# A change to a kernel

A Trainium2 kernel in raw Bass. Each change is traced through the code before it is run; then its result is given, and at the end why.

## The inputs

From the reference program:

~~~python
kernel_name = 'mk_perceiver_d2_seqx_r8_e969d4'
~~~

The reference program's inputs, by name, type and shape:

~~~text
x: float32 [16, 64, 256]
ctx_512: float32 [16, 128, 64]
L0_xattn_Wq: float32 [2048, 256]
L0_xattn_w_kc_q: float32 [16, 128, 192]
L0_xattn_w_kc_kv: float32 [16, 128, 64]
L0_xattn_W_qr: float32 [16, 192, 64]
L0_xattn_W_kr: float32 [16, 64, 64]
L0_xattn_Wo: float32 [256, 2048]
L0_attn_Wq: float32 [256, 256]
L0_attn_Wk: float32 [256, 256]
L0_attn_Wv: float32 [256, 256]
L0_attn_Wo: float32 [256, 256]
L0_ffn_SU_ug: float32 [256]
L0_ffn_SU_dp: float32 [1024]
L0_ffn_Wscale_ug: float32 [2048]
L0_ffn_Wscale_dp: float32 [256]
L0_ffn_W_up: float32 [1024, 256]
L0_ffn_W_gate: float32 [1024, 256]
L0_ffn_W_down: float32 [256, 1024]
L1_xattn_Wq: float32 [256, 256]
L1_xattn_Wkv_expand: float32 [512, 64]
L1_xattn_Wout: float32 [256, 256]
L1_attn_W_qkv: float32 [8192, 256]
L1_attn_W_z: float32 [4096, 256]
L1_attn_W_a: float32 [32, 256]
L1_attn_W_b: float32 [32, 256]
L1_attn_conv_w: float32 [8192, 4]
L1_attn_A_log: float32 [32]
L1_attn_dt_bias: float32 [32]
L1_attn_norm_w: float32 [128]
L1_attn_W_out: float32 [256, 4096]
L1_ffn_gate_w: float32 [32, 256]
L1_ffn_Wg: float32 [32, 96, 256]
L1_ffn_Wu: float32 [32, 96, 256]
L1_ffn_Wd: float32 [32, 256, 96]
~~~

## The kernel

This version passes the check below. Parts that the changes do not touch are left out, as marked.

~~~python
import numpy as np
import concourse.bass as bass
from concourse import mybir
from contextlib import ExitStack
F32 = mybir.dt.float32
ALU = mybir.AluOpType
ACT = mybir.ActivationFunctionType
AX = mybir.AxisListType
P = 128
B, S, D = 16, 64, 256
TILES = B * S // P
DC = D // P
# ... lines 13 to 19 left out
HK, HV, DK = 16, 32, 128
# ... lines 21 to 26 left out
def shape_constants():
    cols, at = [], {}
# ... lines 29 to 32 left out
        at[name] = (sum(c.shape[1] for c in cols), a.shape[1])
# ... lines 34 to 40 left out
    put("ident", i == j)
# ... lines 42 to 69 left out
def build(nc, d, out):
    root = ExitStack()
    with root:
# ... lines 73 to 99 left out
        PS = root.enter_context(nc.psum_tensor("PS", [P, 8, 512], F32))
        def C(name, rows=P):
            o, n = CONST_AT[name]
            return con[0:rows, o:o + n]
# ... lines 104 to 108 left out
        b1 = sb(mid, "b1", [P, 4, 2048])
# ... lines 110 to 117 left out
        phase1(nc, d, sb, semaphores, C, over, X, HT, PS, con, carrier, bn, mv, ve, rstd, hn, kvr, kvT, ctT, TTd, W2, weights, early, b1, q)
        phase2(nc, d, sb, semaphores, C, over, each, X, HT, PS, carrier, bn, mv, ve, rstd, hn, kvr, kvT, ctT, TTd, W2, weights, early, yA, acc, th, b1, q)
# ... lines 120 to 123 left out
def phase1(nc, d, sb, semaphores, C, over, X, HT, PS, con, carrier, bn, mv, ve, rstd, hn, kvr, kvT, ctT, TTd, W2, weights, early, b1, q):
# ... lines 125 to 127 left out
    with ExitStack() as ctx:
        aw, xw, xkv, ug, dn, wsd, su, sud = weights
        cxT, cxr = (b1[:, k, :].rearrange("p (b l) -> p b l", l=L) for k in range(2))
        cx, cr = (b1[:, 2, k * 1024:(k + 1) * 1024].rearrange("p (b c) -> p b c", c=DCTX) for k in range(2))
        wsu = b1[:, 3, :]
# ... lines 133 to 152 left out
        with nc.Block() as block:
            @block.sync
            def _(sp):
# ... lines 156 to 167 left out
                def load_queries():
# ... lines 169 to 172 left out
                    for t in range(4):
                        for r in range(2):
                            sp.dma_start(b1[64 * r:64 * r + DCTX, t, :].rearrange("p (b n) -> p b n", b=2)[:, :, 0:512],
# ... lines 176 to 209 left out
                for r in (slice(0, DCTX), slice(DCTX, 2 * DCTX)):
# ... lines 211 to 229 left out
            def _(pe):
                def turn(t):
# ... lines 232 to 234 left out
                    for c in range(DC):
                        mm = pe.transpose(PS[:, TILE_BANK[t], c * P:(c + 1) * P], hn[:, t % 4, c * P:(c + 1) * P], C("ident"))
# ... lines 237 to 246 left out
                def fold_pair(u):
# ... lines 248 to 250 left out
                    for t in range(3):
                        for r in range(2):
                            rows = slice(64 * r, 64 * r + R0)
# ... lines 254 to 271 left out
                def keys(u, f):
# ... lines 273 to 275 left out
                    for t in range(3):
                        for c in range(2):
                            for r in range(2):
                                rows = slice(64 * r, 64 * r + 64)
# ... lines 280 to 304 left out
            def _(a):
                def keep_hT(t):
                    a.wait_ge(s["turned"], t + 1)
                    a.activation(HT[:, :, t * P:(t + 1) * P], PS[:, TILE_BANK[t], 0:D].rearrange("p (c n) -> p c n", c=DC),
                                 ACT.Copy).then_inc(s["hT"], 1)
                def folded(h):
                    u, p = h // 2, h % 2
                    a.wait_ge(s["cf"], h + 1)
                    a.activation(cw[:, u % 2, :, :].rearrange("p k (t r n) -> p k t r n", t=3, r=2)[:, :, :, p, :],
                                 PS[:, 0, 0:DC * CQ].rearrange("p (k t n) -> p k t n", k=DC, t=3), ACT.Copy).then_inc(s["cs"], 1)
                def folded_pair(u):
                    a.wait_ge(s["wf"], u + 1)
                    a.activation(mw[:, u % 2, :, :], PS[:, 1, 0:3 * DCTX].rearrange("p (t n) -> p t n", t=3), ACT.Copy).then_inc(s["ms"], 1)
                    a.activation(W2[:, u, :], PS[:, 1, D:2 * D], ACT.Copy).then_inc(s["ws"], 1)
                def swap(u, f):
# ... lines 320 to 323 left out
                    for to, of in ((0, 32), (32, 0), (64, 96), (96, 64)):
                        y = a.activation(sw[to:to + 32, f, :], x[of:of + 32, :], ACT.Copy)
                    y.then_inc(s[f"sw{f}"], 1)
                def keep_keys(u, f):
# ... lines 328 to 330 left out
                    a.activation(tts[:, f, :].rearrange("p (b r s) -> p r b s", b=4, r=2),
                                 PS[:, qbank(f, 0):qbank(f, 0) + 2, 0:256].rearrange("p r (b s) -> p r b s", b=4), ACT.Copy).then_inc(s[f"ts{f}"], 1)
# ... lines 333 to 364 left out
            def _(v):
# ... lines 366 to 417 left out
                def butterfly(k):
                    flat = dn[:, :, :].rearrange("p c n -> p (c n)")
                    src, dst = ((flat, b1[:, 0, :]), (b1[:, 0, :], b1[:, 1, :]), (b1[:, 1, :], flat))[k]
# ... lines 421 to 438 left out
                v.wait_ge(s["cons"], 16)
                for u in range(PAIRS0):
                    rope(u, 0)
                    if 1 <= u <= 6:
                        latent(u - 1)
                    rope(u, 1)
                    if 4 <= u <= 6:
                        butterfly(u - 4)
def phase2(nc, d, sb, semaphores, C, over, each, X, HT, PS, carrier, bn, mv, ve, rstd, hn, kvr, kvT, ctT, TTd, W2, weights, early, yA, acc, th, b1, q):
    SLOTS = 4
    PER_SLOT = ("tt sc sm ex nr nn tp pt cx ct qk vm q vv kb av ot "
                "out res stats root turned hT fh fhs ug th fy")
    with ExitStack() as ctx:
        aw, xw, xkv, ug, dn, wsd, su, sud = weights
        b2 = sb(ctx, "b2", [P, SLOTS, 2048])
        hT = sb(ctx, "hT", [P, SLOTS, DC, P])
        qT = sb(ctx, "qT", [P, SLOTS, DC, P])
        oT = sb(ctx, "oT", [P, SLOTS, DC, P])
        vb = sb(ctx, "vb", [P, SLOTS, 2 * PAIRS, 2, HD])
        mx = sb(ctx, "mx", [P, SLOTS, 16])
        rs = sb(ctx, "rs", [P, SLOTS, 16])
        s = semaphores(ctx, "f_pe f_act vzero w_pj w_tap w_conv w_th w_y "
                       + " ".join(f"{n}{p}" for n in PER_SLOT.split() for p in range(SLOTS)), "p2_")
        ctx.callback(lambda: nc.clear_and_free_semaphores(list(q.values())))
        def at(t):
            return t % SLOTS, t // SLOTS
        def queries(p, b):
            return b1[:, p, b * 1024:b * 1024 + 512].rearrange("p (g n) -> p g n", n=P)
        def probs_x(p, b):
            return b2[:, p, b * 1024:(b + 1) * 1024].rearrange("p (g l) -> p g l", l=L)
        def probs_xT(p, b):
            return b1[:, p, b * 1024:(b + 1) * 1024].rearrange("p (g h s) -> p g h s", h=2, s=S)
        def ctxT(p):
            return b2[:, p, 0:1024].rearrange("p (g n) -> p g n", n=P)
        def keys(p):
            return b1[:, p, 0:1024].rearrange("p (q h s) -> p q h s", q=4, s=S)
        def column(g):
            return g % 4 // 2 * 4 + g // 4 * 2 + g % 2
        def probs(p):
            return b2[:, p, 0:1024].rearrange("p (h s) -> p h s", s=S)
        def probsT(p):
            return b2[:, p, 1024:2048].rearrange("p (g n) -> p g n", n=P)
        def bank(p, k):
            return PS[:, 2 * p + k, :]
        def both(p):
            return PS[:, 2 * p:2 * p + 2, :].rearrange("p k n -> p (k n)")
        def chunks(ap):
            return ap.rearrange("p (c n) -> p c n", c=DC)
        TURN_BANK = (1, 0, 1, 0)
        wk, wv, wz, wc, wo, nw, wab, al, dtb = early
        with nc.Block() as block:
            @block.sync
            def _(sp):
                def load(t):
                    p, n = at(t)
                    if t == SLOTS:
                        sp.wait_ge(q["st1"], H0 * 16)
                    sp.wait_ge(s[f"sc{p}"], n * 4)
                    for r in range(2):
                        sp.dma_start(b1[64 * r:64 * r + DCTX, p, :].rearrange("p (b n) -> p b n", b=2)[:, :, 0:512],
                                     TTd[:, 2 * t:2 * t + 2, 8 * r:8 * r + 8, :].rearrange("p b h s -> p b (h s)")).then_inc(s[f"tt{p}"], 16)
                load(4); load(5); load(6); load(7)
            @block.tensor
            def _(pe):
                def fold_down():
                    for k in range(4):
                        mm = pe.matmul(PS[:, 4 + k, :], C("had"), dn[:, 2 * k:2 * k + 2, :], start=True, stop=True)
                    mm.then_inc(s["f_pe"], 1)
                def score_x(t, b):
                    p, n = at(t)
                    if b == 0:
                        if n:
                            pe.wait_ge(s[f"tt{p}"], n * 32)
                        else:
                            pe.wait_ge(q[f"tl{p}"], 32)
                        if n:
                            pe.wait_ge(s[f"hT{p}"], n * 4)
                        elif p >= 2:
                            pe.wait_ge(s["f_act"], 1)
                    else:
                        pe.wait_ge(s[f"sm{p}"], n * 10 + 2)
                    for g in range(H0 // 4):
                        for r in range(2):
                            rows = slice(64 * r, 64 * r + DCTX)
                            mm = pe.matmul(PS[:, 2 * p + r, g * L:(g + 1) * L], queries(p, b)[rows, g, :],
                                           kvT[rows, 2 * t + b, :], start=True, stop=True)
                    mm.then_inc(s[f"sc{p}"], 1)
                def turn_x(t, b):
                    p, n = at(t)
                    pe.wait_ge(s[f"nn{p}"], n * 4 + b + 1)
                    if b == 0:
                        pe.wait_ge(s[f"sm{p}"], n * 10 + 4)
                    else:
                        pe.wait_ge(s[f"pt{p}"], n * 4 + 1)
                    for g in range(H0 // 2):
                        mm = pe.transpose(PS[:, 2 * p + g // 4, (g % 4) * P:(g % 4 + 1) * P], probs_x(p, b)[:, g, :], C("ident"))
                    mm.then_inc(s[f"tp{p}"], 1)
                def context(t):
                    p, n = at(t)
                    pe.wait_ge(s[f"pt{p}"], n * 4 + 2)
                    for b in range(2):
                        for h in range(2):
                            mm = pe.matmul(PS[64 * h:64 * h + DCTX, 2 * p + b, :], kvr[:, 2 * t + b, :], probs_xT(p, b)[:, :, h, :],
                                           start=True, stop=True)
                        mm.then_inc(s[f"cx{p}"], 1)
                def out_x(t):
                    p, n = at(t)
                    pe.wait_ge(s[f"ct{p}"], n * 2 + 2)
                    for g in range(H0 // 2):
                        mm = pe.matmul(PS[:, 2 * p, 0:D], ctxT(p)[:, g, :], W2[:, g, :], start=(g == 0), stop=(g == H0 // 2 - 1))
                    mm.then_inc(s[f"out{p}"], 1)
                def turn(t, q):
                    p, n = at(t)
                    pe.wait_ge(s[f"stats{p}"], (n * 4 + q) * 4 + 4)
                    for c in range(DC):
                        mm = pe.transpose(PS[:, 2 * p + TURN_BANK[q], c * P:(c + 1) * P], hn[:, p, c * P:(c + 1) * P], C("ident"))
                    mm.then_inc(s[f"turned{p}"], 1)
                def project(t, a):
                    p, n = at(t)
                    wq = aw[:, :, 0:D] if a == 0 else xw[:, :, 0:D]
                    pe.wait_ge(s[f"hT{p}"], n * 4 + 2 * a + 1)
                    for c in range(DC):
                        for k in range(DC):
                            mm = pe.matmul(PS[:, 2 * p, c * P:(c + 1) * P], wq[:, k, c * P:(c + 1) * P], hT[:, p, k, :],
                                           start=(k == 0), stop=(k == DC - 1))
                    for c in range(DC):
                        if a == 0:
                            for k in range(DC):
                                mm = pe.matmul(PS[:, 2 * p, D + c * P:D + (c + 1) * P], aw[:, k, D + c * P:D + (c + 1) * P], hT[:, p, k, :],
                                               start=(k == 0), stop=(k == DC - 1))
                        else:
                            mm = pe.matmul(PS[:, 2 * p, D + c * P:D + (c + 1) * P], xkv[:, c * P:(c + 1) * P],
                                           ctT[:, t, :, :], start=True, stop=True)
                    mm.then_inc(s[f"qk{p}"], 1)
                    if a == 0:
                        for k in range(DC):
                            mm = pe.matmul(PS[:, 2 * p + 1, 0:D], hT[:, p, k, :], aw[:, k, 2 * D:3 * D], start=(k == 0), stop=(k == DC - 1))
                    else:
                        mm = pe.matmul(PS[:, 2 * p + 1, 0:D], ctT[:, t, :, :].rearrange("p b s -> p (b s)"), xkv[:, D:2 * D], start=True, stop=True)
                    mm.then_inc(s[f"vm{p}"], 1)
                def scores(t, a):
                    p, n = at(t)
                    pe.wait_ge(s[f"kb{p}"], n * 2 + a + 1)
                    pe.wait_ge(s[f"vv{p}"], (n * 2 + a) * 4 + 4)
                    for c in range(DC):
                        for b in range(2):
                            for r in range(2):
                                rows = slice(64 * r, 64 * r + 64)
                                mm = pe.matmul(PS[64 * b:64 * b + S, 2 * p + r, c * 256:(c + 1) * 256], qT[rows, p, c, b * S:(b + 1) * S],
                                               keys(p)[rows, 2 * c + b, :, :].rearrange("p h s -> p (h s)"), start=True, stop=True)
                    mm.then_inc(s[f"sc{p}"], 1)
                def turn_p(t, a):
                    p, n = at(t)
                    pe.wait_ge(s[f"nn{p}"], n * 4 + a + 3)
                    for g in range(PAIRS):
                        mm = pe.transpose(PS[:, 2 * p + g // 4, (g % 4) * P:(g % 4 + 1) * P], b2[:, p, g * P:(g + 1) * P], C("ident"))
                    mm.then_inc(s[f"tp{p}"], 1)
                def values(t, a):
                    p, n = at(t)
                    pe.wait_ge(s[f"pt{p}"], n * 4 + a + 3)
                    for b in range(2):
                        for g in range(PAIRS):
                            r = 32 * (g % 4)
                            o = (g // 4) * P + b * S
                            mm = pe.matmul(PS[r:r + 32, 2 * p, o:o + S], vb[:, p, b * PAIRS + g, :, :].rearrange("p h d -> p (h d)"),
                                           probsT(p)[:, column(g), b * S:(b + 1) * S], start=True, stop=True, tile_position=(0, r))
                    mm.then_inc(s[f"av{p}"], 1)
                def project_out(t, a):
                    p, n = at(t)
                    wo = aw[:, :, 3 * D:4 * D] if a == 0 else xw[:, :, D:2 * D]
                    pe.wait_ge(s[f"ot{p}"], n * 2 + a + 1)
                    for k in range(DC):
                        mm = pe.matmul(PS[:, 2 * p + 1, 0:D], oT[:, p, k, :], wo[:, k, :], start=(k == 0), stop=(k == DC - 1))
                    mm.then_inc(s[f"out{p}"], 1)
                def w_project(k):
                    if k == 0:
                        pe.wait_ge(s["hT0"], 8)
                    elif k == 2:
                        pe.wait_ge(s["w_conv"], 3)
                    w = wk if k < 2 else wv
                    for c in range(DC):
                        o = c * 2 * DK + (k % 2) * DK
                        mm = pe.matmul(PS[:, k % 2, :], w[:, o:o + DK], HT[:, c, 0:512], start=(c == 0), stop=(c == DC - 1))
                    mm.then_inc(s["w_pj"], 1)
                def w_ab():
                    for p in range(3):
                        pe.wait_ge(s[f"hT{p}"], 8)
                    for n in range(TILES - 1):
                        for k in range(DC):
                            pe.matmul(PS[:, 5, n * 2 * HV:(n + 1) * 2 * HV], HT[:, k, n * P:(n + 1) * P], wab[:, k, :],
                                      start=(k == 0), stop=(k == DC - 1))
                def hadamard(t):
# ... lines 631 to 650 left out
                def down(t):
# ... lines 652 to 654 left out
                    for m in range(IC):
                        mm = pe.matmul(PS[:, 2 * p, 0:D], b2[:, p, 1024 + m * P:1024 + (m + 1) * P], dn[:, m, :],
# ... lines 657 to 663 left out
                out_x(3); values(0, 0); turn(2, 0); project_out(0, 0); project(2, 0); turn_p(1, 0); turn(0, 1); turn(3, 0)
                hadamard(0); scores(2, 0); up_gate(0, 0); values(1, 0); project(3, 0); project_out(1, 0); up_gate(0, 1)
                scores(3, 0); turn(1, 1); turn_p(2, 0); hadamard(1); down(0); up_gate(1, 0); values(2, 0); turn(0, 2)
                project_out(2, 0); project(0, 1); up_gate(1, 1); scores(0, 1); turn(2, 1); turn_p(3, 0); hadamard(2); down(1)
                values(3, 0); up_gate(2, 0); turn(1, 2); project_out(3, 0); turn_p(0, 1); project(1, 1); values(0, 1)
                up_gate(2, 1); turn(3, 1); project_out(0, 1); scores(1, 1); hadamard(3); down(2); up_gate(3, 0); turn(0, 3)
                turn(2, 2); score_x(4, 0); project(2, 1); turn_p(1, 1); up_gate(3, 1); values(1, 1); scores(2, 1)
                project_out(1, 1); down(3); score_x(4, 1); turn(1, 3); score_x(5, 0); turn(3, 2); project(3, 1); turn_p(2, 1)
                turn_x(4, 0); score_x(5, 1); scores(3, 1); turn_x(4, 1); values(2, 1); context(4); project_out(2, 1)
                turn_x(5, 0); out_x(4); turn(2, 3); turn_x(5, 1); score_x(6, 0); turn_p(3, 1); context(5); values(3, 1)
                turn(4, 0); score_x(6, 1); project_out(3, 1); out_x(5); project(4, 0); turn(3, 3); turn_x(6, 0)
                score_x(7, 0); scores(4, 0); turn_x(6, 1); turn(5, 0); score_x(7, 1); context(6); project(5, 0); out_x(6)
                turn_x(7, 0); turn_p(4, 0); scores(5, 0); values(4, 0); turn_x(7, 1); project_out(4, 0); turn(6, 0)
                context(7); project(6, 0); out_x(7); turn(4, 1); scores(6, 0); turn_p(5, 0); hadamard(4); values(5, 0)
                up_gate(4, 0); turn(7, 0); project_out(5, 0); project(7, 0); turn_p(6, 0); up_gate(4, 1); scores(7, 0)
                values(6, 0); turn(5, 1); project_out(6, 0); down(4); hadamard(5); turn(6, 1); up_gate(5, 0); hadamard(6)
                turn_p(7, 0); turn(4, 2); up_gate(6, 0); values(7, 0); project(4, 1); project_out(7, 0); up_gate(6, 1)
                scores(4, 1); turn(7, 1); up_gate(5, 1); hadamard(7); down(6); up_gate(7, 0); down(5); up_gate(7, 1)
                turn(6, 2); turn(5, 2); turn_p(4, 1); project(6, 1); project(5, 1); down(7); scores(5, 1); scores(6, 1)
                values(4, 1); project_out(4, 1); turn(7, 2); project(7, 1); scores(7, 1); turn_p(5, 1); turn(4, 3)
                values(5, 1); turn_p(6, 1); project_out(5, 1); w_project(0); values(6, 1); w_project(1); project_out(6, 1)
                turn_p(7, 1); w_project(2); values(7, 1); project_out(7, 1); turn(5, 3); turn(6, 3); w_ab(); turn(7, 3)
            @block.scalar
            def _(a):
                def keep_fold():
                    a.wait_ge(s["f_pe"], 1)
                    for m in range(IC):
                        y = a.activation(dn[:, m, :], PS[:, 4 + m // 2, m % 2 * D:(m % 2 + 1) * D], ACT.Copy, scale=sud[:, m:m + 1])
                    y.then_inc(s["f_act"], 1)
                def exp_x(t, b):
                    p, n = at(t)
                    a.wait_ge(s[f"sm{p}"], n * 10 + 2 * b + 2)
                    a.activation(probs_x(p, b), probs_x(p, b), ACT.Exp).then_inc(s[f"ex{p}"], 1)
                def keep_x(t, b):
                    p, n = at(t)
                    a.wait_ge(s[f"tp{p}"], n * 4 + b + 1)
                    a.activation(b1[:, p, b * 1024:(b + 1) * 1024], both(p), ACT.Copy).then_inc(s[f"pt{p}"], 1)
                def keep_context(t):
                    p, n = at(t)
                    for b in range(2):
                        a.wait_ge(s[f"cx{p}"], n * 2 + b + 1)
                        a.activation(ctxT(p)[:, :, b * S:(b + 1) * S], bank(p, b).rearrange("p (g s) -> p g s", s=S),
                                     ACT.Copy).then_inc(s[f"ct{p}"], 1)
                def keep_hT(t, q):
                    p, n = at(t)
                    a.wait_ge(s[f"turned{p}"], n * 4 + q + 1)
                    x = bank(p, TURN_BANK[q])
                    if q == 1:
                        for c in range(DC):
                            y = a.activation(hT[:, p, c, :], x[:, c * P:(c + 1) * P], ACT.Copy, scale=su[:, c:c + 1])
                        y.then_inc(s[f"hT{p}"], 1)
                    elif q == 3:
                        a.activation(HT[:, :, t * P:(t + 1) * P], chunks(x[:, 0:D]), ACT.Copy).then_inc(s[f"hT{p}"], 1)
                    else:
                        a.activation(hT[:, p, :, :], chunks(x[:, 0:D]), ACT.Copy).then_inc(s[f"hT{p}"], 1)
                def keep_qv(t, k):
                    p, n = at(t)
                    a.wait_ge(s[f"qk{p}"], n * 2 + k + 1)
                    a.activation(qT[:, p, :, :], chunks(bank(p, 0)[:, 0:D]), ACT.Copy).then_inc(s[f"q{p}"], 1)
                    a.wait_ge(s[f"vm{p}"], n * 2 + k + 1)
                    for b in range(2):
                        for h in range(2):
                            a.activation(vb[64 * h:64 * h + S, p, b * PAIRS:(b + 1) * PAIRS, h, :],
                                         PS[64 * b:64 * b + S, 2 * p + 1, 0:D].rearrange("p (g h d) -> p g h d", h=2, d=HD)[:, :, h, :],
                                         ACT.Copy).then_inc(s[f"vv{p}"], 1)
                def exp(t, k):
                    p, n = at(t)
                    a.wait_ge(s[f"sm{p}"], n * 10 + k * 3 + 7)
                    a.activation(probs(p), probs(p), ACT.Exp, scale=(1.0 / 8, 1.0 / 4)[k]).then_inc(s[f"ex{p}"], 1)
                def keep_p(t, k):
                    p, n = at(t)
                    a.wait_ge(s[f"tp{p}"], n * 4 + k + 3)
                    a.activation(b2[:, p, 1024:2048], both(p), ACT.Copy).then_inc(s[f"pt{p}"], 1)
                def keep_o(t, k):
                    p, n = at(t)
                    a.wait_ge(s[f"av{p}"], n * 2 + k + 1)
                    a.activation(oT[:, p, :, :], chunks(bank(p, 0)[:, 0:D]), ACT.Copy).then_inc(s[f"ot{p}"], 1)
                def w_tap(k):
                    a.wait_ge(s["w_pj"], k + 1)
                    if k == 2:
                        a.wait_ge(s["w_y"], 1)
                    a.activation(acc[:, k % 2, :], PS[:, k % 2, :], ACT.Copy, scale=wc[:, 0, 4 * k + 3:4 * k + 4]).then_inc(s["w_tap"], 1)
                def w_tanh(k):
                    a.wait_ge(s["w_conv"], 3 * k + 3)
                    a.activation(th[:, k % 2, :], acc[:, k % 2, :], ACT.Tanh, scale=0.5).then_inc(s["w_th"], 1)
                def keep_hadamard(t):
                    p, n = at(t)
                    a.wait_ge(s[f"fh{p}"], n + 1)
                    a.activation(qT[:, p, :, :], chunks(bank(p, 1)[:, 0:D]), ACT.Copy, scale=D ** -0.5).then_inc(s[f"fhs{p}"], 1)
                def tanh(t, b):
                    p, n = at(t)
                    a.wait_ge(s[f"ug{p}"], n * 2 + b + 1)
                    a.activation(b2[:, p, b * 512:(b + 1) * 512], bank(p, 1), ACT.Tanh, scale=0.5).then_inc(s[f"th{p}"], 1)
                keep_fold(); exp_x(0, 0); exp_x(1, 0); exp_x(0, 1); keep_x(0, 0); exp_x(1, 1); keep_x(0, 1); exp_x(2, 0)
                keep_x(1, 0); keep_context(0); exp_x(3, 0); keep_x(1, 1); exp_x(2, 1); keep_context(1); keep_x(2, 0)
                exp_x(3, 1); keep_hT(0, 0); keep_x(2, 1); keep_qv(0, 0); keep_x(3, 0); keep_context(2); keep_hT(1, 0)
                keep_x(3, 1); keep_qv(1, 0); exp(0, 0); keep_context(3); keep_p(0, 0); exp(1, 0); keep_o(0, 0); keep_hT(2, 0)
                keep_qv(2, 0); keep_hT(0, 1); keep_hT(3, 0); keep_p(1, 0); keep_hadamard(0); tanh(0, 0); keep_o(1, 0)
                exp(2, 0); keep_qv(3, 0); tanh(0, 1); keep_hT(1, 1); keep_p(2, 0); keep_hadamard(1); exp(3, 0); tanh(1, 0)
                keep_o(2, 0); keep_hT(0, 2); keep_qv(0, 1); tanh(1, 1); keep_hT(2, 1); keep_p(3, 0); keep_hadamard(2)
                exp(0, 1); keep_o(3, 0); tanh(2, 0); keep_hT(1, 2); keep_p(0, 1); keep_qv(1, 1); keep_o(0, 1); tanh(2, 1)
                keep_hT(3, 1); keep_hadamard(3); exp(1, 1); tanh(3, 0); keep_hT(0, 3); keep_hT(2, 2); keep_qv(2, 1)
                keep_p(1, 1); exp_x(4, 0); tanh(3, 1); keep_o(1, 1); exp(2, 1); keep_hT(1, 3); keep_hT(3, 2); exp_x(4, 1)
                keep_qv(3, 1); exp_x(5, 0); keep_x(4, 0); keep_p(2, 1); keep_x(4, 1); keep_o(2, 1); keep_context(4)
                exp_x(5, 1); keep_x(5, 0); exp(3, 1); keep_hT(2, 3); keep_x(5, 1); keep_p(3, 1); exp_x(6, 0); keep_o(3, 1)
                keep_context(5); keep_hT(4, 0); exp_x(6, 1); keep_qv(4, 0); keep_hT(3, 3); keep_x(6, 0); keep_x(6, 1)
                exp_x(7, 0); keep_hT(5, 0); keep_context(6); exp(4, 0); keep_qv(5, 0); exp_x(7, 1); keep_x(7, 0)
                keep_p(4, 0); keep_o(4, 0); keep_x(7, 1); keep_hT(6, 0); exp(5, 0); keep_context(7); keep_qv(6, 0)
                keep_hT(4, 1); keep_p(5, 0); keep_hadamard(4); keep_o(5, 0); exp(6, 0); tanh(4, 0); keep_hT(7, 0)
# ... lines 773 to 780 left out
            def _(g):
                def share_x(t, b):
                    p, n = at(t)
                    g.wait_ge(s[f"nr{p}"], n * 8 + 2 * b + 2)
                    g.tensor_tensor(probs_x(p, b), probs_x(p, b), each(rs[:, p, b * 8:(b + 1) * 8], L), ALU.mult).then_inc(s[f"nn{p}"], 1)
# ... lines 786 to 810 left out
            def _(v):
                def spread_x(t, b):
                    p, n = at(t)
                    m = mx[:, p, b * 8:(b + 1) * 8]
                    x = both(p).rearrange("p (g l) -> p g l", l=L)
# ... lines 816 to 818 left out
                    v.tensor_tensor(probs_x(p, b), x, each(m, L), ALU.subtract).then_inc(s[f"sm{p}"], 1)
                def sums_x(t, b):
# ... lines 821 to 823 left out
                    v.tensor_reduce(r, probs_x(p, b), AX.X, ALU.add).then_inc(s[f"nr{p}"], 1)
# ... lines 825 to 854 left out
                def mask_spread(t, a):
# ... lines 856 to 858 left out
                    v.tensor_tensor(x, both(p).rearrange("p (h s) -> p h s", s=S), over(C("tril" if a == 0 else "neg"), NH),
# ... lines 860 to 881 left out
                def glu(t, b):
                    p, n = at(t)
                    y = b2[:, p, 1024 + b * 512:1024 + (b + 1) * 512]
                    v.wait_ge(s[f"th{p}"], n * 2 + b + 1)
                    v.scalar_tensor_tensor(y, b2[:, p, b * 512:(b + 1) * 512], 1.0, bank(p, 1), ALU.add, ALU.mult).then_inc(s[f"fy{p}"], 1)
# ... lines 887 to 916 left out
def phase3(nc, d, sb, semaphores, C, over, each, X, HT, PS, carrier, early, yA, acc, th, bn, mv, ve, rstd, hn, wg0):
    TK = B * S
    with ExitStack() as ctx:
# ... lines 920 to 959 left out
        dl = sb(ctx, "dl", [P, 2, TILES, DK])
# ... lines 961 to 976 left out
        def y(c0, c1, o, n):
            half = yA if o < 512 else yB
            return half[:, c0:c1, o % 512:o % 512 + n]
        def wide(b0):
            return PS[:, b0:b0 + 2, :].rearrange("p k n -> p (k n)")
# ... lines 982 to 1005 left out
        with nc.Block() as block:
# ... lines 1007 to 1092 left out
            def _(pe):
# ... lines 1094 to 1148 left out
                def decay_sums(h):
# ... lines 1150 to 1157 left out
                            pe.wait_ge(s["xa"], h * 2 - 4)
                        if h == 0:
                            pe.matmul(PS[:, 6 + hv, :], C("after"), flat(gm[:, hv, :, :]), start=True, stop=True).then_inc(s["dps"], 1)
                    if h > 0:
                        for c in range(4):
                            for b in range(2):
                                for hv in range(2):
                                    r, w = slice(64 * b, 64 * b + S), slice(place(hv, b), place(hv, b) + S)
                                    mm = pe.matmul(PS[r, 6 + hv, c * P:(c + 1) * P], C("after")[w, w], flat(gm[w, hv, :, :])[:, c * P:(c + 1) * P],
                                                   start=True, stop=True)
                        mm.then_inc(s["dps"], 2)
                def scores_q(h):
                    pe.wait_ge(s["y"], h * NQ + (4 if h > 0 else 5))
                    if h > 0:
                        pe.wait_ge(s["dg"], h * 2)
                    if h == 2:
                        pe.wait_ge(s["gz"], 2)
                    if h > 2:
                        pe.wait_ge(s["ogs"], h * 2 - 3)
                    for n in range(TILES):
                        for b in range(2):
                            o = n * P + b * S
                            mm = pe.matmul(PS[64 * b:64 * b + S, 4, n * S:(n + 1) * S], y(1, 2, o, S)[:, 0, :], y(1, 2, o, S)[:, 0, :],
                                           start=True, stop=True)
                    mm.then_inc(s["qq"], 1)
                def scores_k(h):
                    if h == 1 or h == 2:
                        pe.wait_ge(s["vc"], h * 2)
                    if h > 2:
                        pe.wait_ge(s["ogs"], h * 2 - 2)
                    for n in range(TILES):
                        for b in range(2):
                            o = n * P + b * S
                            mm = pe.matmul(PS[64 * b:64 * b + S, 2 + n // 4, (n % 4) * P:(n % 4 + 1) * P], y(0, 1, o, S)[:, 0, :],
                                           y(0, 2, o, S), start=True, stop=True)
                    mm.then_inc(s["kk"], 1)
                def turn_v(h, hv):
                    pe.wait_ge(s["y"], h * NQ + 6 + 2 * hv)
                    if hv == 1:
                        pe.wait_ge(s["vc"], h * 2 + 1)
                    elif h < 2:
                        pe.wait_ge(s["av"], h * 2 + 2)
                        pe.wait_ge(s["pd"], h * 2 + 2)
                    else:
                        pe.wait_ge(s["xa"], h * 2 - 3)
                    for n in range(TILES):
                        mm = pe.transpose(PS[:, 2 + n // 4, (n % 4) * P:(n % 4 + 1) * P], y(2 + hv, 3 + hv, n * P, P)[:, 0, :], C("ident"))
                    mm.then_inc(s["vt"], 1)
                def cross(j):
                    pe.wait_ge(s["t16"], j * 64 + 64)
                    if j + 1 < HK:
                        pe.wait_ge(s["e"], j * 2 + 4)
                    else:
                        pe.wait_ge(s["xa"], j * 2 - 2)
                    for n in range(TILES):
                        for b in range(2):
                            for hv in range(2):
                                r, w = slice(64 * b, 64 * b + S), place(hv, b)
                                mm = pe.matmul(PS[w:w + S, 6 + hv, n * 2 * SUB:(n + 1) * 2 * SUB], AT[r, j % 2, hv, n, :],
                                               left(T[r, :, :, :])[:, hv * TILES + n, :, :], start=True, stop=True)
                    mm.then_inc(s["x"], 1)
                def grow(j):
                    pe.wait_ge(s["xs"], j * 3 + 2)
                    pe.wait_ge(s["u16"], j * 128 + 128)
                    for n in range(TILES):
                        for b in range(2):
                            for hv in range(2):
                                r, w = slice(64 * b, 64 * b + S), place(hv, b)
                                mm = pe.matmul(PS[r, 6 + hv, 256 + n * 2 * SUB:256 + (n + 1) * 2 * SUB], TT16[w:w + S, hv, n, :],
                                               Xs[w:w + S, hv * TILES + n, :], start=True, stop=True)
                    mm.then_inc(s["yy"], 1)
                def lower_cross(j):
                    pe.wait_ge(s["tu"], j + 1)
                    pe.wait_ge(s["todd"], j * 64 + 64)
                    for n in range(TILES):
                        for b in range(2):
                            for hv in range(2):
                                r, w = slice(64 * b, 64 * b + S), place(hv, b)
                                mm = pe.matmul(PS[w:w + S, 6 + hv, n * 2 * SUB:(n + 1) * 2 * SUB], AT[r, j % 2, hv, n, :], T[r, hv, n, 0:2 * SUB],
                                               start=True, stop=True)
                    mm.then_inc(s["x"], 1)
                def mix(j):
                    pe.wait_ge(s["tu"], j + 1)
# ... lines 1241 to 1250 left out
                    for n in range(TILES):
                        for b in range(2):
                            for hv in range(2):
                                r, w = slice(64 * b, 64 * b + S), place(hv, b)
                                mm = pe.matmul(PS[w:w + S, 4 + hv, n * S:(n + 1) * S], T[r, hv, n, :], PT[r, j % 2, hv, n, :],
                                               start=(n == 0), stop=(n == TILES - 1))
                    mm.then_inc(s["mt"], 2)
                def correct(j):
                    pe.wait_ge(s["xs"], j * 3 + 3)
                    pe.wait_ge(s["zs"], j + 1)
                    for n in range(TILES):
                        for b in range(2):
                            for hv in range(2):
                                w, m = place(hv, b), hv * TILES + n
                                mm = pe.matmul(PS[w:w + 2 * SUB, 4 + hv, n * S + 2 * SUB:(n + 1) * S], Xs[w:w + S, m, :], Zs[w:w + S, hv, n, :],
                                               start=False, stop=True, skip_group_check=True)
                    mm.then_inc(s["ct"], 1)
                def outs(j):
                    pe.wait_ge(s["mss"], j * 2 + 2)
                    pe.wait_ge(s["vc"], j * 2 + 2)
                    for n in range(TILES):
                        for b in range(2):
                            for hv in range(2):
                                w = slice(64 * b, 64 * b + S)
                                r = w if hv == 0 else slice(64 * (1 - b), 64 * (1 - b) + S)
                                mm = pe.matmul(PS[w, obank(hv) + n // 4, (n % 4) * P:(n % 4 + 1) * P], Ms[r, hv, n, :], V[r, hv, n, :],
                                               start=True, stop=True)
                                if n == TILES - 1 and b == 1:
                                    mm.then_inc(s["o"], 1)
                def turn_out(g, hv):
                    pe.wait_ge(s[f"og{hv}"], g + 1)
                    if g == 0 and hv == 0:
                        pe.wait_ge(s["dg"], 5)
                        pe.wait_ge(s["z2"], 6)
                    elif g == 0:
                        pe.wait_ge(s["ogs"], 1)
                    elif hv == 1:
                        if g < LAST:
                            pe.wait_ge(s["vc"], g * 2 + 4)
                        else:
                            pe.wait_ge(s["xa"], g * 2 - 1)
                    b0 = tbank(g, hv)
                    for n in range(TILES):
                        mm = pe.transpose(PS[:, b0 + n // 4, (n % 4) * P:(n % 4 + 1) * P], dl[:, hv, n, :], C("ident"))
                    mm.then_inc(s["ogt"], 1)
                def project_out(g, m):
                    if m == 0:
                        pe.wait_ge(s["ogs"], g * 2 + 2)
                        pe.wait_ge(s["wof"], g + 1)
                        if g + 2 < HK:
                            pe.wait_ge(s["av"], g * 2 + 6)
                            pe.wait_ge(s["pd"], g * 2 + 6)
                    if m == 2 and g < LAST:
                        pe.wait_ge(s["gz"], g * 2 + 3)
                    if m == 2 and g == LAST:
                        pe.wait_ge(s["xa"], g * 2)
                    for w in range(2):
                        n = 2 * m + w
                        for hv in range(2):
                            mm = pe.matmul(PS[:, wbank(m), w * D:(w + 1) * D], ogT[:, hv, n * P:(n + 1) * P], wo[:, hv, :],
                                           start=(hv == 0), stop=(hv == 1))
                    if m % 2:
                        mm.then_inc(s["wo"], 1)
                def second():
                    project(2, 0)
                    project(2, 1)
                    turn_v(1, 1)
                    decay_sums(2)
                    project(2, 2)
                    project_z(1, 0)
                    project(2, 3)
                    project_z(1, 1)
                    project(2, 4)
                    project(2, 5)
                    scores_q(2)
                    scores_k(2)
                    cross(1)
                    turn_out(0, 0)
                    grow(1)
                    project(2, 6)
                    turn_out(0, 1)
# ... lines 1332 to 1439 left out
            def _(a):
                def tap(h, q):
# ... lines 1442 to 1446 left out
                    a.activation(acc[:, flows(h, q), :], PS[:, qbank(h, q), :], ACT.Copy, scale=wc[:, h % 2, 4 * c + 3:4 * c + 4]).then_inc(s["tap"], 1)
# ... lines 1448 to 1461 left out
                def keep_X(j):
                    a.wait_ge(s["x"], j * 2 + 1)
                    for c in range(2):
                        a.activation(Xs[:, :, c * SUB:(c + 1) * SUB].rearrange("p (h n) s -> p h n s", h=2),
                                     PS[:, 6:8, 0:256].rearrange("p h (n c s) -> p h n c s", c=2, s=SUB)[:, :, :, c, :], ACT.Copy,
                                     scale=C("rows")[:, c:c + 1]).then_inc(s["xs"], 1)
                def keep_lower(j):
                    a.wait_ge(s["x"], j * 2 + 2)
                    a.activation(flat2(Xs[:, :, :]).rearrange("p (h n) -> p h n", h=2), PS[:, 6:8, 0:256], ACT.Copy, scale=C("rows")[:, 2:3]).then_inc(s["xs"], 1)
                def keep_Z(j):
                    a.wait_ge(s["mt"], j * 2 + 2)
                    a.activation(matrices(Zs[:, :, :, :]), wide(4).rearrange("p (m s) -> p m s", s=S)[:, :, 2 * SUB:S],
                                 ACT.Copy).then_inc(s["zs"], 1)
# ... lines 1475 to 1479 left out
                def keep_v(h, hv):
# ... lines 1481 to 1483 left out
                    if hv == 0:
                        a.activation(flat(V[:, 0, :, :]), wide(2), ACT.Copy).then_inc(s["vc"], 1)
                    else:
                        a.activation(flat(V[64:P, 1, :, :]), wide(2)[0:64, :], ACT.Copy)
                        a.activation(flat(V[0:64, 1, :, :]), wide(2)[64:P, :], ACT.Copy).then_inc(s["vc"], 1)
                def swap_scale(h):
# ... lines 1490 to 1492 left out
                    a.activation(skx[64:P, h % 2, :], sk[0:64, h % 2, :], ACT.Copy)
                    a.activation(skx[0:64, h % 2, :], sk[64:P, h % 2, :], ACT.Copy).then_inc(s["sx"], 1)
                def scale_wo(g):
                    a.wait_ge(s["oin"], g * 16 + 16)
                    a.activation(wo[:, :, :], wo[:, :, :], ACT.Copy, scale=nw[:, :]).then_inc(s["wof"], 1)
                def keep_out(g, hv):
# ... lines 1499 to 1501 left out
                    a.activation(ogT[:, hv, :], wide(tbank(g, hv)), ACT.Copy).then_inc(s["ogs"], 1)
# ... lines 1503 to 1585 left out
                a.activation(nw[:, :], nw[:, :], ACT.Copy, scale=DK ** -0.5 / 4).then_inc(s["nws"], 1)
# ... lines 1587 to 1591 left out
                a.activation(gs[64:P, :, :], other[0:64], ACT.Copy)
                a.activation(gs[0:64, :, :], other[64:P], ACT.Copy).then_inc(s["gsw"], 1)
# ... lines 1594 to 1650 left out
            def _(g):
# ... lines 1652 to 1700 left out
                def gates(j):
# ... lines 1702 to 1705 left out
                    for hv in range(2 if j < LAST else 1):
                        g.wait_ge(s["gz"], j * 2 + 2 - hv)
                        for n in range(0, TILES, 2):
                            m = g.tensor_tensor(dl[:, hv, n:n + 2, :], dl[:, hv, n:n + 2, :], each(ms[:, hv, n:n + 2], DK), ALU.mult)
# ... lines 1710 to 1755 left out
            def _(v):
# ... lines 1757 to 1829 left out
                def gate(j, hv):
                    v.wait_ge(s[f"us{hv}"], j + 1)
                    v.wait_ge(s["z2"], j * 4 + 4)
                    v.tensor_tensor(dl[:, hv, :, :], wide(obank(hv)).rearrange("p (n c) -> p n c", c=DK),
# ... lines 1834 to 1979 left out
                def last():
# ... lines 1981 to 1996 left out
                    v.tensor_tensor(dl[:, 1, :, :], dl[:, 1, :, :], each(ms[:, 1, :], DK), ALU.mult).then_inc(s["og1"], 1)
# ... lines 1998 to 2023 left out
def phase4(nc, d, sb, semaphores, C, over, each, X, HT, PS, carrier, bn, mv, ve, rstd, hn, wg0, out):
# ... lines 2025 to 2030 left out
    with ExitStack() as ctx:
# ... lines 2032 to 2054 left out
        with nc.Block() as block:
            @block.sync
            def _(sp):
# ... lines 2058 to 2062 left out
                for c in range(1, MC // PIECE):
                    m = slice(c * PIECE, (c + 1) * PIECE)
                    sp.dma_start(wgu[:, (c - 1) * PIECE:c * PIECE, :, :, :], d["moe_gu"][:, m, :, :, :]).then_inc(s[f"wup{c}"], 16)
                    if c < 3:
                        m = slice((c - 1) * MC // 2, c * MC // 2)
# ... lines 2068 to 2073 left out
            def _(pe):
                def turn(f, t):
# ... lines 2076 to 2078 left out
                    for c in range(DC):
                        mm = pe.transpose(turned(f, t)[:, c * P:(c + 1) * P], hn[:, t, c * P:(c + 1) * P], C("ident"))
# ... lines 2081 to 2092 left out
                def turn_weights(f):
# ... lines 2094 to 2096 left out
                    for t in range(HALF):
                        mm = pe.transpose(weights(f)[:, t, :], rw4[:, t, :, :].rearrange("p e r -> p (e r)"), C("ident"))
# ... lines 2099 to 2156 left out
            def _(a):
                def keep_hT(f, t, k):
                    n = f * HALF + t
                    a.wait_ge(s["turned"], k + 1 if f == 0 else HALF + k // 2 * 2 + 2)
                    a.activation(HT[:, :, n * P:(n + 1) * P], turned(f, t).rearrange("p (c n) -> p c n", c=DC), ACT.Copy).then_inc(s["hT"], 1)
# ... lines 2162 to 2164 left out
                def keep_weights(f):
                    a.wait_ge(s["wt"], f + 1)
                    a.activation(WB[:, f, :].rearrange("p (t n) -> p t n", t=HALF), weights(f), ACT.Copy, scale=0.5).then_inc(s["wb"], 1)
# ... lines 2168 to 2335 left out
~~~

## The check

Each version is built for the chip and then run in the instruction-level simulator with its race detector on. The run must end, and the outputs must be finite and agree with the reference within bounds. A version can fail by a data race, a semaphore race, a deadlock, NaN or inf, wrong values, a read of memory that it has not written, or a refusal by the build. The simulator fills memory that was never written with NaN and refuses most reads of bytes that still belong to an earlier tile.

## Change 1, to the kernel above

~~~diff
--- before.py
+++ after.py
@@ -1191,6 +1191,10 @@
                             mm = pe.matmul(PS[64 * b:64 * b + S, 2 + n // 4, (n % 4) * P:(n % 4 + 1) * P], y(0, 1, o, S)[:, 0, :],
                                            y(0, 2, o, S), start=True, stop=True)
                     mm.then_inc(s["kk"], 1)
+                def flip(to, x):
+                    for r, c in ((0, 0), (64, 0)):
+                        mm = pe.transpose(to[:, r:r + 64], x[r:r + 64, :], C("ident")[r:r + 64, r:r + 64], tile_position=(r, c))
+                    return mm
                 def turn_v(h, hv):
                     pe.wait_ge(s["y"], h * NQ + 6 + 2 * hv)
                     if hv == 1:
@@ -1201,7 +1205,7 @@
                     else:
                         pe.wait_ge(s["xa"], h * 2 - 3)
                     for n in range(TILES):
-                        mm = pe.transpose(PS[:, 2 + n // 4, (n % 4) * P:(n % 4 + 1) * P], y(2 + hv, 3 + hv, n * P, P)[:, 0, :], C("ident"))
+                        mm = flip(PS[:, 2 + n // 4, (n % 4) * P:(n % 4 + 1) * P], y(2 + hv, 3 + hv, n * P, P)[:, 0, :])
                     mm.then_inc(s["vt"], 1)
                 def cross(j):
                     pe.wait_ge(s["t16"], j * 64 + 64)
@@ -1291,7 +1295,7 @@
                             pe.wait_ge(s["xa"], g * 2 - 1)
                     b0 = tbank(g, hv)
                     for n in range(TILES):
-                        mm = pe.transpose(PS[:, b0 + n // 4, (n % 4) * P:(n % 4 + 1) * P], dl[:, hv, n, :], C("ident"))
+                        mm = flip(PS[:, b0 + n // 4, (n % 4) * P:(n % 4 + 1) * P], dl[:, hv, n, :])
                     mm.then_inc(s["ogt"], 1)
                 def project_out(g, m):
                     if m == 0:
~~~

### Trace

1. The diff, hunk by hunk.
 - Hunk 1 adds `flip(to, x)` in phase 3's PE block. It issues two transposes, at `(r, c)` = (0, 0) and (64, 0), each with a `tile_position`, and returns the last.
 - Hunk 2, `turn_v`: one full transpose per `n` becomes `flip`. It touches banks 2 and 3, `y(2 + hv, 3 + hv, ...)` and semaphore `vt`.
 - Hunk 3, `turn_out`: the same for `dl[:, hv, n, :]`, into `tbank(g, hv)` and the next bank, with semaphore `ogt`.

2. Shapes and values. `x` is [128, 128] in both callers, since `y(...)[:, 0, :]` drops the channel axis and `dl` has rows of DK = 128. For r = 0, `x[0:64, :]` is 64 x 128 against `ident[0:64, 0:64]`, giving 128 x 64 in `to[:, 0:64]`. For r = 64, the diagonal block `ident[64:128, 64:128]` is again an identity, and the result goes to `to[:, 64:128]`. Output column r + i holds x's row r + i, so the arithmetic equals the old transpose. No off-diagonal block is lost.

3. Is the tile position consistent with the operands? The inputs start at partitions 0 and 64 and the output at partition 0, so (0, 0) and (64, 0) match. A contraction over 64 partitions with 128 output partitions already occurs in `score_x`, whose `rows = slice(64 * r, 64 * r + DCTX)` feeds all of `PS[:, 2 * p + r, ...]`. The outputs are within one bank: 64 fp32 columns at offset (n % 4) * 128 + r, ending at 512 at most. Whether the builder's `transpose` takes `tile_position` is not shown; `values` passes it to `matmul`.

4. Semaphore counts. `mm.then_inc(s["vt"], 1)` and `mm.then_inc(s["ogt"], 1)` still fire once per call, on the second transpose of n = 7. Does that cover the earlier fifteen? The Trainium skill's TensorE page says that matmuls complete in program order and that a single increment on the last tile's matmul is sound. The readers `keep_v` and `keep_out` therefore see the same counts.

5. PSUM placement in `turn_v`, by hand.
 - n = 0: r = 0 reads array rows 0-63 and writes bank 2, all 128 partitions, columns 0-63. r = 64 reads array rows 64-127 and writes bank 2, all 128 partitions, columns 64-127.
 - n = 3: bank 2, columns 384-447, then 448-511.
 - n = 4: bank 3, columns 0-63, then 64-127.
 - n = 7: bank 3, columns 384-447, then 448-511.
 Each adjacent pair has different row tiles, one bank and the same four quadrants.

6. Does anything order the pair? `flip` has no wait or increment between its two iterations, and both are on PE. Queue order fixes start order and completion order, but it does not keep the executions apart. The TensorE page has matmuls of different row groups running concurrently, about 4 ns apart. The PSUM page says that different row tiles cannot access one PSUM bank at the same time and that software must separate them. It reports a collision error for such writes into one bank x quadrant at four or more fp32 columns. Here there are 64 columns. Disjoint columns do not help, because the bank x quadrant is what is shared. The suspicion stands.

7. Do other row-tiled writes in the kernel share this shape? `scores` and `score_x` send row half r to bank `2 * p + r`, so the banks differ. `outs` and `decay_sums` reuse a bank from both row halves, but their outputs are 64-partition slices in opposite halves, for instance `PS[w, obank(hv) + n // 4, ...]` with w = 64b, so the quadrants differ. `flip` gives both row tiles all four quadrants of one bank. It lacks both separations.

8. `turn_out`. The body of `tbank` is left out, but both halves of one `flip` receive the same `to`, hence the same bank whatever it returns. The same collision arises for every g, hv and n. Consecutive calls also alternate 64, 0, 64 inside a bank, so pairs across n collide too.

9. Other engines. The waits in front of `turn_v` and `turn_out` are unchanged, and the union of bytes written is the same as before. No new cross-engine access appears.

10. Weighing. The values, shapes and semaphore counts hold. The fault met first is in phase 3's first `turn_v` call: two unsynchronised TensorE writes from row tiles 0 and 64 into bank 2 on the same quadrants. It recurs for every n on every schedule, and `turn_out` repeats it. A race detector that counts PSUM bank conflicts should report this. A refusal of the keyword is a smaller possibility. The forecast is a PSUM bank conflict.

Verdict before the run: it fails with a data race (chance of passing: 7 in 100).

### Result

The version failed with a data race.

~~~text
PsumBankConflict: PSUM bank conflict (core 0): PE WRITE(PS) and the earlier PE WRITE(PS) both use PSUM bank 2, partitions 0-31, and nothing orders them: the earlier instruction is PE instruction #1927 and engine PE is only synchronized with PE instructions through #1916. PSUM collision: two Tensor Engine matmuls from different row tiles (stationary operands at SBUF partitions 0 and 64, tiling mode 64x128) write the same PSUM bank quadrant (partitions 0-127 and 0-127) without ordering. The PE array runs different row tiles of one tiling mode concurrently; on trn2 this is NRT error 1004 (PSUM_COLLISION) at 4 or more fp32 columns per matmul and silently wrong sums at 1-2 columns.
Prior Instruction I-5221 :  PE Matmult wait:S[p3_pd]>=2 out=[dt.float32@PS_set+1024:[[4096, 128], [1, 64]]] in=[dt.float32@con_set:[[1840, 64], [1, 64]], dt.float32@kvT_set+1024:[[2048, 64], [1, 128]]] start_tensor_calc=True stop_tensor_calc=True is_transpose=True tile_size=(64, 128) tile_position=(0, 0) 
Current Instruction I-5222 :  PE Matmult out=[dt.float32@PS_set+1088:[[4096, 128], [1, 64]]] in=[dt.float32@con_set+117824:[[1840, 64], [1, 64]], dt.float32@kvT_set+132096:[[2048, 64], [1, 128]]] start_tensor_calc=True stop_tensor_calc=True is_transpose=True tile_size=(64, 128) tile_position=(64, 0) 
~~~

## Trying a fix

Steps 5 and 6 found it: I-5221 and I-5222 are `turn_v`'s first `flip`, writing bank 2 at offsets 1024 and 1088 from row tiles 0 and 64. A repair must separate quadrants or supply a wait or an explicit drain, or put both writes on one row tile; splitting columns of `x` inside `flip` mends `turn_out` too, without another semaphore.

~~~diff
--- before.py
+++ after.py
@@ -1193,6 +1193,6 @@
                     mm.then_inc(s["kk"], 1)
                 def flip(to, x):
-                    for r, c in ((0, 0), (64, 0)):
-                        mm = pe.transpose(to[:, r:r + 64], x[r:r + 64, :], C("ident")[r:r + 64, r:r + 64], tile_position=(r, c))
+                    for r, c in ((0, 0), (0, 64)):
+                        mm = pe.transpose(to[c:c + 64, :], x[:, c:c + 64], C("ident"), tile_position=(r, c))
                     return mm
                 def turn_v(h, hv):
~~~

Each half now contracts all 128 partitions from row tile 0 and writes partitions 0-63 or 64-127, so the pair shares no quadrant. `context` already writes such column halves into one bank. Output row c + i is column c + i of `x`, so the halves form the old transpose, and the counts stay the same. The remaining risk is that the builder restricts a transpose at tile position (0, 64); that is small. Chance of passing: 90 in 100.

The patched version was refused by the build.

~~~text
DOES NOT COMPILE: (Matmult: I-5222)Source Kernel "kernel:"File "kernel.py",line 1196 [INTERNAL_ERROR] [NCC_IBIR151] PSUM partition on transpose matrix multiplication outputs must be 0, got partition 64 instead!
[cut]
~~~

### A second try, on top of the first

The first cause stands, but its patch fell short: the build stopped before any race check. I-5222 at line 1196 is `flip`'s second iteration. With `c` = 64 its output `to[c:c + 64, :]` starts at partition 64, while the message demands that a transpose's PSUM output start at partition 0. The first patch made the quadrants disjoint by exactly that start. A repair must keep row tile 0 and separate output halves without transpose mode. `context` shows the legal form: a `pe.matmul` contracting 128 partitions into `PS[64 * h:64 * h + DCTX, ...]`. Since matmul computes `lhsT.T @ rhs`, `x[:, c:c + 64]` against the identity gives the 64 by 128 turned half. Keeping row halves of a transpose would instead need a wait or an explicit drain between writes to one bank, the wait with new semaphore counts. The edit in `flip` serves both callers.

~~~diff
--- before.py
+++ after.py
@@ -1194,5 +1194,5 @@
                 def flip(to, x):
                     for r, c in ((0, 0), (0, 64)):
-                        mm = pe.transpose(to[c:c + 64, :], x[:, c:c + 64], C("ident"), tile_position=(r, c))
+                        mm = pe.matmul(to[c:c + 64, :], x[:, c:c + 64], C("ident"), start=True, stop=True, tile_position=(r, c))
                     return mm
                 def turn_v(h, hv):
~~~

An ordinary matmul may write from partition 64, as `context` and `scores` do, and both halves use row tile 0 with disjoint quadrants. Each output sums one value times 1 and 127 values times 0, so finite inputs keep the result. `start=True` on each call leaves nothing to accumulate, and the counts stay. The risks are a non-finite or unwritten input and a dtype rule hidden in left-out lines; both look small. Chance of passing: 90 in 100.

The patched version passed the check.

The run confirms that `flip` with column halves passes for both callers; the patched version was not run on a chip. The patch cures the fault without a wait, giving up row tiling and transpose mode. The first try's "must separate quadrants or supply a wait" left out separate banks. For the same reason "A repair must keep row tile 0" and "would instead need a wait" are too strong: row half k could go to bank `2 + k` in `turn_v`, eight blocks of 64 columns, if `keep_v` rearranged `wide(2)`.

## Why change 1 failed

The rule that decides is on the Trainium skill's PSUM page: different row tiles may not write one bank x quadrant at the same time, and software must keep them apart. Before the change each transpose took `C("ident")` whole and all 128 rows, so there were no separate row tiles. A chip would be harmed: at 64 fp32 columns per write, that page measures error 1004 on trn2.

The trace in hindsight. The forecast was right. Steps 5 and 6 decided it and hold: step 5 placed the pair in bank 2, and step 6 applied the row-tile rule to it. Step 10 named the first place correctly.

The result settles step 3's open doubt, whether `transpose` takes `tile_position`: that version was built and raced. Step 8 argued without the left-out body of `tbank`, from the shared `to` alone. Its `turn_out` collision was not shown, because the simulator stopped at `turn_v`; the patched version removes the row tiles there too, through the same `flip`.

To carry over. When a full-array transpose or matmul is split into row tiles, check that the tiles write different PSUM banks or different quadrants, or that something orders them. Disjoint columns and PE's in-order completion do not protect one bank x quadrant. When the split is moved to column tiles instead, check the output's start partition: the build refuses a float32 transpose whose PSUM output starts anywhere but at partition 0, while a float32 matmul against the identity may start at partition 64.
